# A change to a kernel

A Trainium2 kernel in raw Bass. Each change is traced through the code before it is run; then its result is given, and at the end why.

## The inputs

From the reference program:

~~~python
kernel_name = 'mk_xattn_ffn_d2_seqx_r8_9b742b'
~~~

The reference program's inputs, by name, type and shape:

~~~text
x: float32 [128, 64, 128]
ctx_1024: float32 [128, 64, 128]
mask_SxS2_ik0: int32 [64, 64]
mask_Bx1x1xS2_if1: int32 [128, 1, 1, 64]
L0_xattn_Wq: float32 [128, 128]
L0_xattn_bq: float32 [128]
L0_xattn_Wk: float32 [128, 128]
L0_xattn_bk: float32 [128]
L0_xattn_Wv: float32 [128, 128]
L0_xattn_bv: float32 [128]
L0_xattn_Wo: float32 [128, 128]
L0_xattn_bo: float32 [128]
L0_ffn_Wr: float32 [8, 128]
L0_ffn_Wqkv: float32 [8, 128, 384]
L0_ffn_Wo: float32 [8, 128, 128]
L1_xattn_sa_wq: float32 [128, 128]
L1_xattn_sa_bq: float32 [128]
L1_xattn_sa_wk: float32 [128, 128]
L1_xattn_sa_bk: float32 [128]
L1_xattn_sa_wv: float32 [128, 128]
L1_xattn_sa_bv: float32 [128]
L1_xattn_sa_wo: float32 [128, 128]
L1_xattn_sa_bo: float32 [128]
L1_xattn_ca_wq: float32 [128, 128]
L1_xattn_ca_bq: float32 [128]
L1_xattn_ca_wk: float32 [128, 128]
L1_xattn_ca_bk: float32 [128]
L1_xattn_ca_wv: float32 [128, 128]
L1_xattn_ca_bv: float32 [128]
L1_xattn_ca_wo: float32 [128, 128]
L1_xattn_ca_bo: float32 [128]
L1_xattn_ff_w1: float32 [128, 512]
L1_xattn_ff_b1: float32 [512]
L1_xattn_ff_w2: float32 [512, 128]
L1_xattn_ff_b2: float32 [128]
L1_xattn_g1: float32 [128]
L1_xattn_b1: float32 [128]
L1_xattn_g2: float32 [128]
L1_xattn_b2: float32 [128]
L1_xattn_g3: float32 [128]
L1_xattn_b3: float32 [128]
L1_ffn_router_w: float32 [16, 128]
L1_ffn_bias: float32 [16]
L1_ffn_gate_w: float32 [16, 128, 128]
L1_ffn_up_w: float32 [16, 128, 128]
L1_ffn_down_w: float32 [16, 128, 128]
L1_ffn_sh_gate_w: float32 [128, 256]
L1_ffn_sh_up_w: float32 [128, 256]
L1_ffn_sh_down_w: float32 [256, 128]
~~~

## The kernel

This version passes the check below. Parts that the changes do not touch are left out, as marked.

~~~python
from contextlib import ExitStack
import numpy as np
import concourse.bass as bass
from concourse import mybir
F32 = mybir.dt.float32
BF16 = mybir.dt.bfloat16
I32 = mybir.dt.int32
F32R = mybir.dt.float32r
ALU = mybir.AluOpType
ACT = mybir.ActivationFunctionType
AX = mybir.AxisListType
P = 128
D = 128
S = 64
# ... lines 15 to 17 left out
TILES = 4
GB = 2 * TILES
TOK = TILES * P
NG = BATCH // GB
# ... lines 22 to 27 left out
COLS = {}
_at = 0
for _n, _w in [("a0", ATTN_W), ("ident", P), ("headmask", 4), ("a1", ATTN_W), ("a2", ATTN_W),
               ("g1", D), ("b1", D), ("g2", D), ("b2", D), ("g3", D), ("b3", D), ("ff2b", D),
# ... lines 32 to 38 stand in the diff
FIRST = COLS["a1"][0]
class Signals:
    def __init__(self, nc, prefix):
        self.nc, self.prefix, self.taken = nc, prefix, []
    def __enter__(self):
        return self
    def __exit__(self, *_):
# ... lines 46 to 51 left out
class Layer:
    def __init__(self, C, a, at):
        self.a, self.at = a, at
# ... lines 55 to 70 left out
    def own(self, g):
        return g - self.at
def in_layers(eng, layers, prep, step):
    prep(0, 0, layers[0])
    last = len(layers) * NG - 1
    for n, L in enumerate(layers):
        if n == 0:
            step(L.at, 0, True, L, None, L)
        else:
            step(L.at, 0, False, L, layers[n - 1], L)
        with eng.Fori(0, NG // 2 - 1) as i:
            for s in (1, 0):
                step(i * 2 + (L.at + 2 - s), s, False, L, L, L)
        step(L.at + NG - 1, 1, False, L, L, layers[n + 1] if n + 1 < len(layers) else None)
def attention_phase(nc, ps, C, x_res, y_res, x_in, ctx_in, key_mask, run, ahead=(), setup=None):
    load_x = 0 in run
    post_norm = 0 not in run
    layers = [Layer(C, a, n * NG) for n, a in enumerate(run)]
    crossing = [L for L in layers if L.cross]
    a = run[0]
    with ExitStack() as ctx:
        def sb(name, shape, dt=F32):
            return ctx.enter_context(nc.sbuf_tensor(f"{name}{a}", shape, dt))
        sem = ctx.enter_context(Signals(nc, f"a{a}_"))
# ... lines 95 to 98 left out
        qd = sb("qd", [P, 2, TOK])
        kblk = sb("kblk", [P, 2, GB, HQ, S])
        vblk = sb("vblk", [P, 2, GB, HH, 32])
        srcT = sb("srcT", [P, TOK])
# ... lines 103 to 112 left out
        on = sb("on", [P, 2, 2, D])
        onT = sb("onT", [P, 2, 2 * P])
        if crossing:
            ctxT = sb("ctxT", [P, 2, TOK])
# ... lines 117 to 136 left out
        x_loaded = [sem(f"x_loaded{s}_") for s in (0, 1)]
        c_loaded = [sem(f"c_loaded{s}_") for s in (0, 1)]
        m_loaded = [sem(f"m_loaded{s}_") for s in (0, 1)]
# ... lines 140 to 145 left out
        xn_ready = sem("xn_ready")
# ... lines 147 to 193 left out
        def _(sp):
            def loads(g, s):
# ... lines 196 to 199 left out
                if crossing:
                    sp.dma_start(ctxT[:, s], ctx_in[:, bass.ds(g * TOK, TOK)]).then_inc(c_loaded[s], 16)
# ... lines 202 to 204 left out
            for L in crossing:
                if L.a == 0:
                    sp.dma_start(pk[:, 0:FIRST], setup["pack_in"][:, 0:FIRST]).then_inc(pack_loaded, 16)
                loads(0, 0)
                loads(1, 1)
                if L.a == 0:
                    sp.dma_start(pk[:, FIRST:PACK], setup["pack_in"][:, FIRST:PACK]).then_inc(rest_loaded, 16)
# ... lines 212 to 214 left out
                for buffer, array, loaded_ahead in ahead:
                    sp.dma_start(buffer, array).then_inc(loaded_ahead, 16)
                with sp.Fori(0, NG // 2 - 1) as i:
                    for s in (0, 1):
                        sp.wait_ge(prep_ready, nth(i * 2 + (L.at + s), NP, L.nr("v")))
                        sp.sem_inc(passed, 1)
                        if L.a == 2:
                            sp.wait_ge(kmask_bias, nth(i * 2 + s))
                            sp.sem_inc(passed, 1)
                        loads(i * 2 + (s + 2), s)
        @block.gpsimd
        def _(pool):
            def rows_of(L, g):
                return tiles_of(x_res if L.a == 0 else y_res, L.own(g))
            def inputs_of(L, g, s, two_before):
# ... lines 230 to 235 left out
                else:
# ... lines 237 to 239 left out
                    nc.gpsimd.tensor_copy(xn[:, s], rows_of(L, g)).then_inc(xn_ready, 1)
            def with_bias(L, g, s, first):
                if L.a == 1:
                    pool.wait_ge(xn_ready, nth(g))
# ... lines 244 to 252 left out
                    nc.gpsimd.tensor_tensor(sd2[:, m, :], mv2[:, m, :, 1], C["half"][:, 0:2], ALU.pow
                                            ).then_inc(std2, 1)
# ... lines 255 to 280 left out
        def _(act):
            def norm_apply(L, g, s, two_before):
# ... lines 283 to 291 left out
                last.then_inc(xn_ready, 1)
# ... lines 293 to 370 left out
        def _(dve):
            def norm_stats(L, g, s):
                if not L.pre_norm:
                    return
                if load_x:
                    dve.wait_ge(x_loaded[s], loaded(L, g, s))
                for t in range(TILES):
                    last = nc.vector.bn_stats(stats[:, t, :], tiles_of(x_res, L.own(g), t, 1))
                last.then_inc(stats_done, 1)
                dve.wait_ge(stats_done, nth(g))
                dve.sem_inc(passed, 1)
                for t in range(TILES):
                    last = nc.vector.bn_aggr(mv[:, t, :], stats[:, t, :])
                last.then_inc(moments, 1)
                dve.wait_ge(moments, nth(g))
                nc.vector.tensor_scalar(negmean[:, :], mv[:, :, 0], -1.0, None, ALU.mult)
                nc.vector.tensor_scalar(veps[:, :], mv[:, :, 1], EPS, None, ALU.add).then_inc(var_eps, 1)
# ... lines 388 to 425 left out
            def residual(L, g, s, m):
# ... lines 427 to 430 left out
                xs = xb[:, s, 2 * m:2 * m + 2, :]
                if not L.post_norm:
                    nc.vector.tensor_tensor(tiles_of(x_res, L.own(g), 2 * m, 2), pr, xs, ALU.add).then_inc(resid_done, 1)
                    return
                nc.vector.tensor_tensor(t1[:, m], pr, xs, ALU.add).then_inc(resid_done, 1)
# ... lines 436 to 539 left out
        def _(pe):
            def prep_slot(L, g, s, v, start):
# ... lines 542 to 554 left out
                if what == "xT":
                    pe.wait_ge(xn_ready, nth(g))
# ... lines 557 to 569 left out
            def scores(L, g, s, u):
# ... lines 571 to 576 left out
                if L.a == 1:
                    for hf in (0, 1):
                        for w, rows in strips:
                            for b in (0, 1):
                                nc.tensor.matmul(outs[w][64 * b:64 * b + 64, :], C["identb"][rows, hf, :],
                                                 C["qmask"][rows, hf, :].unsqueeze(1).broadcast_to((32, 2 * HQ, S)),
                                                 start=hf == 0, stop=False)
                if L.a == 2:
                    for w, rows in strips:
                        for b in (0, 1):
                            km = kmb[rows, s].rearrange("p (t b) k -> p b t k", b=2)[:, b, 2 * m:2 * m + 2]
                            nc.tensor.matmul(outs[w][64 * b:64 * b + 64, :], C["oneb"][rows, :],
                                             km.unsqueeze(2).broadcast_to((32, 2, HQ, S)), start=True, stop=False)
                for t in (0, 1):
                    for w, rows in strips:
                        for b in (0, 1):
                            n = 2 * (2 * m + t) + b
                            last = nc.tensor.matmul(outs[w][64 * b:64 * b + 64, t * HQ * S:(t + 1) * HQ * S],
                                                    qd[rows, s, n * S:(n + 1) * S],
                                                    kblk[rows, s, n].rearrange("p h k -> p (h k)"),
# ... lines 597 to 646 left out
            def step(g, s, first, of, before, after):
                for v in range(UNITS):
# ... lines 649 to 659 left out
                    if of.a == 0 and not after and v == 2:
# ... lines 661 to 665 left out
                    if after:
                        prep_slot(after, g + 1, 1 - s, v, False)
# ... lines 668 to 671 left out
                if not after:
# ... lines 673 to 696 left out
def tiles_of(t, g, k=0, n=TILES):
    return t[:, bass.ds(g * TILES + k, n), :]
def across(row, n):
    return row.unsqueeze(1).broadcast_to((P, n, D))
# ... lines 701 to 708 stand in the diff
NT = [tiles_at_most(c) for c in range(len(CHUNKS))]
# ... lines 710 to 717 stand in the diff
        def sb(name, shape, dt=F32):
            return ctx.enter_context(nc.sbuf_tensor("late_" + name, shape, dt))
        sem = ctx.enter_context(Signals(nc, "late_"))
        w1 = C["ff1"].rearrange("p (c n) -> p c n", c=F)
# ... lines 722 to 724 left out
        yT = sb("yT", [P, 2, TOK])
        hT = sb("hT", [P, F, TOK])
# ... lines 727 to 744 left out
        YB = [ps[:, i, :] for i in (4, 5)]
# ... lines 746 to 751 left out
        xnT = sb("xnT", [P, TOK])
        ex = sb("ex", [P, NG * TILES * E])
        BT = max(hi - lo for lo, hi in BATCHES) * TILES
# ... lines 755 to 770 left out
        CT = max(hi - lo for lo, hi in CHUNKS) * TILES
# ... lines 772 to 782 left out
        tid_i = sb("tid_i", [P, NTT], I32)
        is_group = sb("is_group", [P, NTT, EG])
        slot = sb("slot", [P, 2, CT])
        slot_i = sb("slot_i", [P, 2, NG * TILES], I32)
        shared = sb("shared", [P, 3, SH, D])
        s_gate_hi = sb("s_gate_hi", [P, SH, D], F32R)
        s_gate_lo = sb("s_gate_lo", [P, SH, D], F32R)
        s_up_hi = sb("s_up_hi", [P, SH, D], F32R)
        s_up_lo = sb("s_up_lo", [P, SH, D], F32R)
        raw = sb("raw", [P, 2, 2, GE, D])
        down = sb("down", [P, 2, GE, D])
        gate_hi = sb("gate_hi", [P, 2, GE, D], F32R)
        gate_lo = sb("gate_lo", [P, 2, GE, D], F32R)
        up_hi = sb("up_hi", [P, 2, GE, D], F32R)
        up_lo = sb("up_lo", [P, 2, GE, D], F32R)
        x_hi = sb("x_hi", [P, 2, TOK], F32R)
        x_lo = sb("x_lo", [P, 2, TOK], F32R)
        XR = 2
        rows = sb("rows", [P, XR, TILES, RW])
        w16 = sb("w16", [P, TILES, GE, EG])
        w4 = sb("w4", [P, 3, TILES, GE])
        sg = hT[:, 0:2]
        act_ = [hT[:, 2], hT[:, 3], yT[:, 0]]
        acc = yb
        fetched = [zb, sb("fetched1", [P, 2, TILES, D])]
# ... lines 808 to 816 left out
        summed = sem("summed")
# ... lines 818 to 831 left out
        xn_ready = sem("xn_ready")
        xT_ready = sem("xT_ready")
        xT_copied = sem("xT_copied")
# ... lines 835 to 842 left out
        sent_off = [sem(f"sent_off{c}_") for c in range(len(CHUNKS))]
        rows_loaded = [sem(f"rows_loaded{i}_") for i in range(XR)]
        w_loaded = [sem(f"w_loaded{i}_") for i in (0, 1)]
        down_loaded = [sem(f"down_loaded{i}_") for i in (0, 1)]
        w_high = sem("w_high")
        w_split = sem("w_split")
        rows_turned = sem("rows_turned")
# ... lines 850 to 852 left out
        x_split = sem("x_split")
        g_ready = sem("g_ready")
        u_ready = sem("u_ready")
        silu_done = sem("silu_done")
        act_ready = sem("act_ready")
        y_ready = sem("y_ready")
        weighed = sem("weighed")
        stored = [sem(f"stored{s}_") for s in (0, 1)]
# ... lines 861 to 877 stand in the diff
        def _(sp):
            for i, array in enumerate((gate_in, up_in, down_in)):
                sp.dma_start(shared[:, i], array[:, 0:SH, :]).then_inc(sh_loaded, 16)
            sp.wait_ge(zero_set, 1)
            for c, n in enumerate(NT):
                sp.dma_start(sent[c].rearrange("(n p t) w -> p n (t w)", p=P, t=TILES),
                             rows[:, 0].rearrange("p t w -> p (t w)").unsqueeze(1).broadcast_to((P, n, TILES * RW))
                             ).then_inc(zeroed, 16)
            def slots_of(arrays, tile):
                c = chunk_of(tile)
                at = (tile - FROM[c]) * TOK
                return arrays[c][at:at + TOK, :].rearrange("(p t) d -> p t d", t=TILES)
            def experts_of(tile):
                if tile in FROM:
                    sp.wait_ge(placing, (chunk_of(tile) + 1) * NS)
                e = sp.value_load(tid_i[0:1, tile:tile + 1], min_val=0, max_val=EG - 1)
                return bass.ds(e * GE + SH, GE)
            def load_weights(tile):
                if tile >= 2:
                    sp.wait_ge(w_split, tile)
                here = experts_of(tile)
                sp.dma_start(raw[:, tile % 2, 0], gate_in[:, here, :]).then_inc(w_loaded[tile % 2], 16)
# ... lines 900 to 906 stand in the diff
                if tile in FROM:
                    lo, hi = CHUNKS[c]
                    sp.wait_ge(sent_off[c], 16 * 2 * (hi - lo) * TILES)
                if tile == 0:
                    sp.wait_ge(zeroed, 32)
                if tile >= XR:
# ... lines 913 to 918 stand in the diff
            for tile in (0, 1):
                load_rows(tile)
            load_weights(2)
            load_rows(2)
            for tile in range(NTT + 1):
                if tile + 3 < NTT:
                    if tile == FROM[1]:
                        load_rows(tile + 2)
                    if chunk_of(tile) == chunk_of(tile + 3):
                        load_rows(tile + 3)
                    load_weights(tile + 3)
# ... lines 930 to 947 stand in the diff
                if g >= 2:
                    pool.wait_ge(summed, g - 1)
                nc.gpsimd.tensor_tensor(yb[:, g % 2], rows_of(y_res, g), across(C["ff2b"], TILES), ALU.add
                                        ).then_inc(yb_ready, 1)
            def norm_power(g):
                s = g % 2
                pool.wait_ge(moments, nth(g))
                if g >= 2:
                    pool.wait_ge(xn_ready, g - 1)
# ... lines 957 to 964 left out
            def relu_step(g):
                s = g % 2
                pool.wait_ge(r_moments, nth(g))
                nc.gpsimd.tensor_tensor(sd[:, :], r_mv[:, :, 1], C["half"][:, 0:TILES], ALU.pow).then_inc(root_done, 1)
# ... lines 969 to 980 left out
            def split_shared():
                pool.wait_ge(w_high, 1)
                nc.gpsimd.tensor_tensor(s_gate_lo[:, :, :], shared[:, 0], s_gate_hi[:, :, :], ALU.subtract)
                nc.gpsimd.tensor_tensor(s_up_lo[:, :, :], shared[:, 1], s_up_hi[:, :, :], ALU.subtract
                                        ).then_inc(w_split, 1)
            def split_weights(tile):
                s = tile % 2
                pool.wait_ge(w_high, tile + 2)
                nc.gpsimd.tensor_tensor(gate_lo[:, s], raw[:, s, 0], gate_hi[:, s], ALU.subtract)
                nc.gpsimd.tensor_tensor(up_lo[:, s], raw[:, s, 1], up_hi[:, s], ALU.subtract).then_inc(w_split, 1)
            def send(c, at, n):
                lo, hi = CHUNKS[c]
                if at == 0:
                    pool.wait_ge(placing, (c + 1) * NS)
                    pool.wait_ge(xn_ready, hi)
                    pool.wait_ge(zeroed, 32)
                for t in range(lo * TILES + at, min(lo * TILES + at + n, hi * TILES)):
                    for j in (0, 1):
                        nc.gpsimd.indirect_dma_start(sent[c], bass.IndirectOffsetOnAxis(slot_i[:, j, t:t + 1], 0), xw[:, t, :],
                                                     None).then_inc(sent_off[c], 16)
            def fetch(g):
                s = g % 2
                if g >= 2:
                    pool.wait_ge(both_added, g - 1)
                c = 0 if g < CHUNKS[0][1] else 1
                if g == CHUNKS[c][0]:
                    for b in (0, 1):
                        pool.wait_ge(stored[b], tiles_stored(FROM[c] + NT[c], b))
                for j in (0, 1):
                    for t in range(TILES):
                        at = g * TILES + t
                        nc.gpsimd.indirect_dma_start(fetched[s][:, j, t, :], None, done[c],
                                                     bass.IndirectOffsetOnAxis(slot_i[:, j, at:at + 1], 0)
                                                     ).then_inc(fetched_here[s], 16)
            nc.gpsimd.memset(rows[:, 0], 0.0).then_inc(zero_set, 1)
            biased_rows(0)
            for g in range(NG):
# ... lines 1018 to 1036 stand in the diff
        def _(act):
            def copy_yT(g):
                act.wait_ge(yT_ready, nth(g))
                nc.scalar.copy(yT[:, g % 2], XB).then_inc(yT_copied, 1)
            def normal_rows(g):
# ... lines 1042 to 1044 left out
                for t in range(TILES):
                    at = g * TILES + t
                    last = nc.scalar.activation(xw[:, at:at + 1, 0:D], x_res[:, at:at + 1, :], ACT.Identity,
                                                bias=nmr[:, g % 2, t:t + 1], scale=rstd[:, g % 2, t:t + 1])
                last.then_inc(xn_ready, 1)
            def copy_xT(g):
                act.wait_ge(xT_ready, nth(g))
                nc.scalar.copy(xnT[:, :], XB).then_inc(xT_copied, 1)
# ... lines 1053 to 1056 left out
            def relu_step(g):
# ... lines 1058 to 1064 left out
                behind_relu(g)
            def behind_relu(g):
                if 0 <= g - 3 < NG:
                    normal_rows(g - 3)
                if 0 <= g - 4 < NG:
                    route_exp(g - 4)
                if 0 <= g - 3 < NG:
                    copy_xT(g - 3)
            def copy_counts(c):
                lo, hi = CHUNKS[c]
                n = EG * (hi - lo) * TILES
                act.wait_ge(counted, c + 1)
                if c > 0:
                    act.wait_ge(placing, c * NS)
                nc.scalar.copy(total_t[:, 0:n], TOTAL[:, 0:n])
                nc.scalar.copy(rank_s[:, 0:n], RANK[:, 0:n]).then_inc(counts_read, 1)
            def high_shared():
                act.wait_ge(sh_loaded, 48)
                nc.scalar.copy(s_gate_hi[:, :, :], shared[:, 0])
                nc.scalar.copy(s_up_hi[:, :, :], shared[:, 1]).then_inc(w_high, 1)
            def high_weights(tile):
# ... lines 1086 to 1092 stand in the diff
                act.wait_ge(rows_turned, n + 1)
                if n >= 2:
                    act.wait_ge(u_ready, jobs(n - 1))
                nc.scalar.copy(x_hi[:, n % 2], XB).then_inc(x_high, 1)
            def silu(k):
                act.wait_ge(g_ready, k + 1)
                nc.scalar.activation(sg[:, k % 2], GB_[k % 2], ACT.Silu).then_inc(silu_done, 1)
# ... lines 1100 to 1106 stand in the diff
                    act.wait_ge(weighed, k)
                for t in range(TILES):
                    last = nc.scalar.activation(acc[:, tile % 2, t:t + 1, :],
                                                YB[k % 2].rearrange("p (t d) -> p t d", d=D)[:, t:t + 1], ACT.Copy,
                                                scale=w4[:, tile % 3, t, 0:1])
                last.then_inc(weighed, 1)
            copy_yT(0)
            for g in range(NG):
# ... lines 1115 to 1144 stand in the diff
                if g >= 1:
                    pe.wait_ge(yT_copied, g)
                if g - 4 > 0:
                    pe.wait_ge(xT_copied, g - 4)
# ... lines 1149 to 1156 stand in the diff
                for t in range(TILES):
                    last = nc.tensor.transpose(XB[:, t * P:(t + 1) * P], xw[:, g * TILES + t, 0:D], ident)
                last.then_inc(xT_ready, 1)
            def logits(g):
# ... lines 1161 to 1167 stand in the diff
                                            start=True, stop=True)
                last.then_inc(logits_ready, 1)
            def count(c, seen):
                lo, hi = CHUNKS[c]
                pe.wait_ge(routing, NR * (sum(b[1] <= hi for b in BATCHES) - 1) + 17)
                pe.wait_ge(exp_done, seen)
                n = EG * (hi - lo) * TILES
                chosen = gin[:, lo * TILES:hi * TILES, :].rearrange("p t g -> p (t g)")
                nc.tensor.matmul(RANK[:, 0:n], C["tri"], chosen, start=True, stop=True)
                nc.tensor.matmul(TOTAL[:, 0:n], C["ones"], chosen, start=True, stop=True).then_inc(counted, 1)
            def relu_step(g):
# ... lines 1179 to 1185 left out
                if g >= 4:
                    logits(g - 4)
                if g >= 2:
                    pe.wait_ge(summed, g - 1)
# ... lines 1190 to 1196 left out
                if g >= 3:
                    turn_tokens(g - 3)
            def product(out, hi, lo, n):
                nc.tensor.matmul(out, hi, x_lo[:, n % 2], start=True, stop=False)
# ... lines 1201 to 1249 stand in the diff
                                                shared[:, 2, j], start=(j == 0), stop=(j == SH - 1))
                last.then_inc(y_ready, 1)
# ... lines 1252 to 1286 stand in the diff
            def add_to_x(g):
                dve.wait_ge(zb_done, nth(g))
                xs = rows_of(x_res, g)
                V.tensor_tensor(xs, zb[:, g % 2], xs, ALU.add).then_inc(x_done, 1)
            def relu_step(g):
# ... lines 1292 to 1295 left out
                V.tensor_tensor(t1[:, :, :], OUTB[g % 2].rearrange("p (t d) -> p t d", d=D), yb[:, g % 2], ALU.add
                                ).then_inc(summed, 1)
                dve.wait_ge(summed, nth(g))
# ... lines 1299 to 1305 left out
                if g >= 1:
                    add_to_x(g - 1)
                    norm_stats(g - 1)
# ... lines 1309 to 1315 left out
            def norm_stats(g):
                s = g % 2
                dve.wait_ge(x_done, nth(g))
                for t in range(TILES):
                    last = V.bn_stats(stats[:, t, :], x_res[:, g * TILES + t, :])
                last.then_inc(stats_done, 1)
                dve.wait_ge(stats_done, g + 1)
                if g >= 2:
                    dve.wait_ge(nmr_done, g - 1)
                for t in range(TILES):
                    last = V.bn_aggr(mv[:, s, t, :], stats[:, t, :])
                last.then_inc(moments, 1)
            def pairs(t, k):
                return t.rearrange("p (n c) -> p n c", c=2)[:, :, k]
            def route(b, parts):
                lo, hi = BATCHES[b]
# ... lines 1332 to 1339 left out
                def of_groups(t):
                    return t[:, 0:ne].rearrange("p (n c) -> p n c", c=GE)
# ... lines 1342 to 1392 left out
                if 3 in parts:
# ... lines 1394 to 1400 left out
                    V.tensor_tensor(of_groups(part), of_groups(biased), chosen.unsqueeze(2).broadcast_to((P, ng, GE)),
                                    ALU.mult).then_inc(routing, 1)
                if 4 in parts:
                    dve.wait_ge(routing, before(18))
                    V.tensor_tensor(of_groups(ggt), of_groups(part), not_chosen.unsqueeze(2).broadcast_to((P, ng, GE)),
# ... lines 1406 to 1430 left out
                if 7 in parts:
# ... lines 1432 to 1440 left out
                    V.scalar_tensor_tensor(xw[:, tiles, D:RW], t16(w), 2.5, a_tile(winv), ALU.mult, ALU.mult
                                           ).then_inc(routing, 1)
            def find_slots(c, parts):
                lo, hi = CHUNKS[c]
# ... lines 1445 to 1454 left out
                mine = slice(FROM[c], FROM[c] + NT[c])
                if 0 in parts:
# ... lines 1457 to 1470 left out
                    V.tensor_tensor_scan(endt[:, :], C["four_ones"], ntiles[:, :], 0.0, ALU.mult, ALU.add
# ... lines 1472 to 1475 left out
                    V.tensor_scalar(ntiles[:, :], startt[:, :], float(TOK), 0.0, ALU.mult, ALU.add
# ... lines 1477 to 1508 left out
            def low_rows(n):
                dve.wait_ge(x_high, n + 1)
                V.tensor_tensor(x_lo[:, n % 2], XB, x_hi[:, n % 2], ALU.subtract).then_inc(x_split, 1)
            def own_weights(tile):
                if tile in FROM:
                    dve.wait_ge(placing, (chunk_of(tile) + 1) * NS)
                dve.wait_ge(rows_loaded[tile % XR], 16 * (tile // XR + 1))
                if tile >= 1:
                    dve.wait_ge(w4_ready, tile)
                V.tensor_tensor(w16[:, :, :, :], rows[:, tile % XR, :, D:RW].rearrange("p t (g e) -> p t e g", g=EG),
                                is_group[:, tile].unsqueeze(1).unsqueeze(1).broadcast_to((P, TILES, GE, EG)), ALU.mult
# ... lines 1520 to 1614 stand in the diff
    NB = 2 * GT
    N = BATCH // NB
    ASCALE = float(D) ** -0.5
    with ExitStack() as ctx:
        def sb(name, shape, dt=F32):
            return ctx.enter_context(nc.sbuf_tensor("ch_" + name, shape, dt))
        sem = ctx.enter_context(Signals(nc, "ch_"))
# ... lines 1622 to 1638 left out
        count = sb("count", [P, 4 * S])
# ... lines 1640 to 1673 left out
        xn_ready = sem("xn_ready")
# ... lines 1675 to 1705 left out
        def tiles(g, k=0, n=GT):
            return x_res[:, bass.ds(g * GT + k, n), :]
# ... lines 1708 to 1720 left out
        def _(pool):
# ... lines 1722 to 1742 left out
        def _(pe):
            def transpose4(out, tiles4, width=P):
                for n, t in enumerate(tiles4):
# ... lines 1746 to 1750 left out
            def make_xT(g):
                pe.wait_ge(xn_ready, nth(g))
# ... lines 1753 to 1892 left out
        def _(act):
# ... lines 1894 to 1986 left out
        def _(dve):
# ... lines 1988 to 1999 left out
            def norm_apply(g):
# ... lines 2001 to 2006 left out
                last.then_inc(xn_ready, 1)
            def choose(g, s, part):
# ... lines 2009 to 2034 left out
                if part == 3:
# ... lines 2036 to 2038 left out
                    V.tensor_tensor_scan(count[:, :], C["resetmask"], chosen[:, :], 0.0, ALU.mult, ALU.add).then_inc(choosing, 1)
                    dve.wait_ge(choosing, nth(g, NC, 10))
                    V.tensor_tensor(slot[:, :], count[:, :], chosen[:, :], ALU.mult).then_inc(choosing, 1)
# ... lines 2042 to 2080 left out
            def add_out(g):
                for n in (0, 1):
                    dve.wait_ge(out_ready, nth(g, 2, n))
                    xs = tiles(g, 4 * n, 4)
# ... lines 2085 to 2118 left out
def build(nc, x_in, ctx_in, q_mask, key_mask, pack_in, wqkv_in, woe_in, gate_in, up_in, down_in, out):
    with ExitStack() as ctx:
        def sb(name, shape, dt=F32):
            return ctx.enter_context(nc.sbuf_tensor(name, shape, dt))
        ps = ctx.enter_context(nc.psum_tensor("ps", [P, 8, 512], F32))
        pack = sb("pack", [P, PACK])
        x_res = sb("x_res", [P, NG * TILES, D])
        C = {"pack": pack}
        for n, (at, w) in COLS.items():
# ... lines 2128 to 2133 left out
        C["half"] = sb("half", [P, 8])
# ... lines 2135 to 2148 left out
        xw = rows_in[:, :].rearrange("p (t w) -> p t w", w=RW)
# ... lines 2150 to 2153 left out
def kernel(**inputs):
# ... lines 2155 to 2158 left out
    def put(name, v, off=0):
        v = np.asarray(v, np.float32)
        v = v.reshape(v.shape[0], -1)
        at = COLS[name][0] + off
# ... lines 2163 to 2180 left out
    row = np.arange(P)
# ... lines 2182 to 2218 left out
~~~

## The check

Each version is built for the chip and then run in the instruction-level simulator with its race detector on. The run must end, and the outputs must be finite and agree with the reference within bounds. A version can fail by a data race, a semaphore race, a deadlock, NaN or inf, wrong values, a read of memory that it has not written, or a refusal by the build. The simulator fills memory that was never written with NaN and refuses most reads of bytes that still belong to an earlier tile.

## Change 1, to the kernel above

~~~diff
--- before.py
+++ after.py
@@ -32,7 +32,7 @@
                ("negmask", P), ("kiota", 64), ("resetmask", 256), ("trig", P), ("wr", 32),
                ("ff1", 4 * D), ("ff1b", 4), ("ff2", 4 * D), ("router", 16), ("rbias", 64),
                ("ereset", 384), ("glowmask", 16), ("ident4", 2 * S), ("tri", P), ("multiples", 16), ("tileno", 32),
-               ("four_ones", 4), ("treset0", 80), ("treset1", 176)]:
+               ("four_ones", 4), ("treset0", 160), ("treset1", 96)]:
     COLS[_n] = (_at, _w)
     _at += _w
 PACK = _at
@@ -701,8 +701,8 @@
 E, SH = 16, 2
 EG, GE = 4, 4
 RW = D + E
-CHUNKS = ((0, 5), (5, NG))
-BATCHES = ((0, 5), (5, 10), (10, NG))
+CHUNKS = ((0, 10), (10, NG))
+BATCHES = ((0, 4), (4, 8), (8, 10), (10, NG))
 def tiles_at_most(c):
     lo, hi = CHUNKS[c]
     return (2 * (hi - lo) * TOK + EG * (TOK - 1)) // TOK
@@ -710,8 +710,9 @@
 FROM = [0, NT[0]]
 NTT = sum(NT)
 PER_GROUP = [(hi - lo) * TILES * P // TOK for lo, hi in CHUNKS]
-ROUTE0, COUNT_AT, SLOTS0, SEND_AT, SENDS = (8, 9, 10, 11), 10, 11, 12, 3
-ROUTE1, COUNT1_AT, SLOTS1, SEND1_AT, FETCH_AT = (0, 1, 2, 3), 2, 4, 5, 15
+ROUTE_A, ROUTE_B = (7, 8, 9, 10), (11, 12, 13, 14)
+REST_AT, ROUTE_D_AT, COUNT1_AT, FIRST_SPLIT = 4, 8, 13, 8
+SLOTS1, SEND1_AT, SENDS1, FETCH_AT = 1, 2, 3, FROM[1] + 2
 def late_phase(nc, ps, C, x_res, xw, y_res, gate_in, up_in, down_in, sent, done, out):
     F = 4
     with ExitStack() as ctx:
@@ -861,17 +862,17 @@
         fetched_here = [sem(f"fetched_here{s}_") for s in (0, 1)]
         first_added = sem("first_added")
         both_added = sem("both_added")
-        row_summed = sem("row_summed")
-        out_stored = [sem(f"out_stored{s}_") for s in (0, 1)]
+        shared_added = sem("shared_added")
+        out_stored = sem("out_stored")
         block = ctx.enter_context(nc.Block())
         def rows_of(t, g):
             return t[:, g * TILES:(g + 1) * TILES]
         def chunk_of(tile):
             return 0 if tile < FROM[1] else 1
         def jobs(n):
-            return GE * n if n <= NTT else GE * NTT + SH * (n - NTT)
+            return SH * n if n <= NG else SH * NG + GE * (n - NG)
         def results(n):
-            return GE * n if n <= NTT else GE * NTT + (n - NTT)
+            return n if n <= NG else NG + GE * (n - NG)
         def tiles_stored(n, s):
             return 16 * ((n - s + 1) // 2)
         @block.sync
@@ -900,7 +901,7 @@
                 sp.dma_start(raw[:, tile % 2, 1], up_in[:, here, :]).then_inc(w_loaded[tile % 2], 16)
             def load_down(tile):
                 if tile >= 2:
-                    sp.wait_ge(y_ready, results(tile - 1))
+                    sp.wait_ge(y_ready, results(NG + tile - 1))
                 sp.dma_start(down[:, tile % 2], down_in[:, experts_of(tile), :]).then_inc(down_loaded[tile % 2], 16)
             def load_rows(tile):
                 c = chunk_of(tile)
@@ -913,6 +914,10 @@
                     sp.wait_ge(rows_turned, tile - XR + 1)
                     sp.wait_ge(w4_ready, tile - XR + 1)
                 sp.dma_start(rows[:, tile % XR], slots_of(sent, tile)).then_inc(rows_loaded[tile % XR], 16)
+            def store_rows(g):
+                sp.wait_ge(both_added, g + 1)
+                sp.dma_start(out[g * TOK:(g + 1) * TOK, :].rearrange("(t p) d -> p t d", p=P), rows_of(x_res, g)
+                             ).then_inc(out_stored, 16)
             for tile in (0, 1):
                 load_weights(tile)
                 load_down(tile)
@@ -930,18 +935,16 @@
                 if 0 < tile and tile + 1 < NTT:
                     load_down(tile + 1)
                 if tile > 0:
-                    sp.wait_ge(weighed, results(tile))
+                    sp.wait_ge(weighed, GE * tile)
                     sp.dma_start(slots_of(done, tile - 1), acc[:, (tile - 1) % 2]).then_inc(stored[(tile - 1) % 2], 16)
                 if tile + 1 == FROM[1]:
                     load_rows(tile + 1)
                     load_rows(tile + 2)
-            for g in range(NG):
-                s = (NTT + g) % 2
-                sp.wait_ge(row_summed, g + 1)
-                sp.dma_start(out[g * TOK:(g + 1) * TOK, :].rearrange("(t p) d -> p t d", p=P), acc[:, s]
-                             ).then_inc(out_stored[s], 16)
-            for s in (0, 1):
-                sp.wait_ge(out_stored[s], 16 * (NG // 2))
+                if 0 <= tile - FETCH_AT - 2 < CHUNKS[0][1]:
+                    store_rows(tile - FETCH_AT - 2)
+            for g in range(NTT + 1 - FETCH_AT - 2, NG):
+                store_rows(g)
+            sp.wait_ge(out_stored, 16 * NG)
         @block.gpsimd
         def _(pool):
             def biased_rows(g):
@@ -1018,19 +1021,18 @@
                 relu_step(g)
                 if g == 2:
                     split_shared()
-                if g >= SEND_AT:
-                    send(0, SENDS * (g - SEND_AT), SENDS)
             norm_power(NG - 1)
-            send(0, SENDS * (NG - SEND_AT), 4 * NG)
+            half = (CHUNKS[0][1] - CHUNKS[0][0]) * TILES // 2
+            send(0, 0, half)
             split_weights(0)
+            send(0, half, half)
             for tile in range(NTT):
                 if tile + 1 < NTT:
                     split_weights(tile + 1)
                 if SEND1_AT <= tile < FROM[1] - 1:
-                    n = -(-(CHUNKS[1][1] - CHUNKS[1][0]) * TILES // (FROM[1] - 1 - SEND1_AT))
-                    send(1, n * (tile - SEND1_AT), n)
-                if tile >= FETCH_AT and (tile - FETCH_AT) % 2 == 0 and (tile - FETCH_AT) // 2 < CHUNKS[0][1]:
-                    fetch((tile - FETCH_AT) // 2)
+                    send(1, SENDS1 * (tile - SEND1_AT), SENDS1)
+                if 0 <= tile - FETCH_AT < CHUNKS[0][1]:
+                    fetch(tile - FETCH_AT)
             for g in range(*CHUNKS[1]):
                 fetch(g)
         @block.scalar
@@ -1086,7 +1088,7 @@
                 s = tile % 2
                 act.wait_ge(w_loaded[s], 32 * (tile // 2 + 1))
                 if tile >= 2:
-                    act.wait_ge(u_ready, jobs(tile - 1))
+                    act.wait_ge(u_ready, jobs(NG + tile - 1))
                 nc.scalar.copy(gate_hi[:, s], raw[:, s, 0])
                 nc.scalar.copy(up_hi[:, s], raw[:, s, 1]).then_inc(w_high, 1)
             def high_rows(n):
@@ -1100,7 +1102,7 @@
             def weigh_first(tile):
                 k = tile * GE
                 act.wait_ge(w4_ready, tile + 1)
-                act.wait_ge(y_ready, k + 1)
+                act.wait_ge(y_ready, NG + k + 1)
                 if tile >= 2:
                     act.wait_ge(stored[tile % 2], tiles_stored(tile - 1, tile % 2))
                 if k >= 1:
@@ -1115,30 +1117,31 @@
                 relu_step(g)
                 if g == 1:
                     high_shared()
-                if g == COUNT_AT:
+            high_rows(0)
+            for g in range(NG):
+                for j in range(SH):
+                    silu(SH * g + j)
+                    if j == 0:
+                        high_rows(g + 1)
+                if g == 0:
                     copy_counts(0)
-            for g in range(NG, NG + 4):
-                behind_relu(g)
-            high_weights(0)
-            high_rows(0)
+                if REST_AT <= g < REST_AT + 4:
+                    behind_relu(NG + g - REST_AT)
+                if g == FIRST_SPLIT:
+                    high_weights(0)
+                if g == COUNT1_AT:
+                    copy_counts(1)
             for tile in range(NTT):
                 for e in range(GE):
-                    silu(tile * GE + e)
+                    silu(SH * NG + tile * GE + e)
                     if e == 1 and tile + 1 < NTT:
                         high_weights(tile + 1)
-                    if e == 2 and tile + 1 != FROM[1]:
-                        high_rows(tile + 1)
+                    if e == 2 and tile + 1 < NTT and tile + 1 != FROM[1]:
+                        high_rows(NG + tile + 1)
                     if e == 3:
                         weigh_first(tile)
-                if tile == COUNT1_AT:
-                    copy_counts(1)
                 if tile + 1 == FROM[1]:
-                    high_rows(tile + 1)
-            for g in range(NG):
-                for j in range(SH):
-                    silu(jobs(NTT + g) + j)
-                    if j == 0 and g + 1 < NG:
-                        high_rows(NTT + g + 1)
+                    high_rows(NG + tile + 1)
         @block.tensor
         def _(pe):
             def turn_y(g):
@@ -1149,8 +1152,10 @@
                 for t in range(TILES):
                     last = nc.tensor.transpose(XB[:, t * P:(t + 1) * P], y_res[:, g * TILES + t, :], ident)
                 last.then_inc(yT_ready, 1)
-            def turn_tokens(g):
+            def turn_tokens(g, turned=0):
                 pe.wait_ge(yT_copied, min(g + 5, NG))
+                if turned:
+                    pe.wait_ge(x_split, turned)
                 if g >= 1:
                     pe.wait_ge(xT_copied, g)
                 pe.wait_ge(xn_ready, nth(g))
@@ -1161,7 +1166,7 @@
                 pe.wait_ge(xT_copied, nth(g))
                 if g >= 1:
                     pe.wait_ge(exp_done, g)
-                if g > COUNT_AT - 4:
+                if g >= NG - 4:
                     pe.wait_ge(counts_read, 1)
                 for t in range(TILES):
                     last = nc.tensor.matmul(LOGITS[:, t * E:(t + 1) * E], xnT[:, t * P:(t + 1) * P], C["router"],
@@ -1201,49 +1206,56 @@
                 nc.tensor.matmul(out, lo, x_hi[:, n % 2], start=False, stop=False)
                 return nc.tensor.matmul(out, hi, x_hi[:, n % 2], start=False, stop=True)
             def turn_rows(n):
-                if n == 0:
-                    pe.wait_ge(xT_copied, NG)
+                if n <= REST_AT + 1:
+                    pe.wait_ge(xT_copied, NG - 3)
                 else:
+                    pe.wait_ge(xT_copied, min(NG - 3 + n - REST_AT - 1, NG))
+                if n > 0:
                     pe.wait_ge(x_split, n)
-                if n < NTT:
-                    pe.wait_ge(rows_loaded[n % XR], 16 * (n // XR + 1))
+                tile = n - NG
+                if tile < 0:
+                    pe.wait_ge(xn_ready, n + 1)
+                else:
+                    pe.wait_ge(rows_loaded[tile % XR], 16 * (tile // XR + 1))
                 for t in range(TILES):
-                    row = rows[:, n % XR, t, 0:D] if n < NTT else xw[:, (n - NTT) * TILES + t, 0:D]
+                    row = rows[:, tile % XR, t, 0:D] if tile >= 0 else xw[:, n * TILES + t, 0:D]
                     last = nc.tensor.transpose(XB[:, t * P:(t + 1) * P], row, ident)
                 last.then_inc(rows_turned, 1)
-            def products(n, k, e):
+            def products(n, e):
+                k = jobs(n) + e
+                tile = n - NG
                 if e == 0:
                     pe.wait_ge(x_split, n + 1)
-                    if n < NTT:
-                        pe.wait_ge(w_split, n + 2)
+                    pe.wait_ge(w_split, max(tile, -1) + 2)
                 if k >= 2:
                     pe.wait_ge(act_ready, k - 1)
-                if n < NTT:
-                    gh, gl, uh, ul = (w[:, n % 2, e] for w in (gate_hi, gate_lo, up_hi, up_lo))
+                if tile >= 0:
+                    gh, gl, uh, ul = (w[:, tile % 2, e] for w in (gate_hi, gate_lo, up_hi, up_lo))
                 else:
                     gh, gl, uh, ul = (w[:, e] for w in (s_gate_hi, s_gate_lo, s_up_hi, s_up_lo))
                 product(GB_[k % 2], gh, gl, n).then_inc(g_ready, 1)
                 product(UB[k % 2], uh, ul, n).then_inc(u_ready, 1)
             def expert_rows(k):
                 tile, e = k // GE, k % GE
-                pe.wait_ge(act_ready, k + 1)
+                job = SH * NG + k
+                pe.wait_ge(act_ready, job + 1)
                 if e == 0:
                     pe.wait_ge(down_loaded[tile % 2], 16 * (tile // 2 + 1))
                 if k < 2:
-                    pe.wait_ge(summed, NG)
+                    pe.wait_ge(shared_added, NG)
                 else:
                     pe.wait_ge(weighed, k - 1)
                 for t in range(TILES):
-                    last = nc.tensor.matmul(YB[k % 2][:, t * D:(t + 1) * D], act_[k % 3][:, t * P:(t + 1) * P],
+                    last = nc.tensor.matmul(YB[k % 2][:, t * D:(t + 1) * D], act_[job % 3][:, t * P:(t + 1) * P],
                                             down[:, tile % 2, e], start=True, stop=True)
                 last.then_inc(y_ready, 1)
             def shared_rows(g):
-                k = jobs(NTT + g)
+                k = SH * g
                 pe.wait_ge(act_ready, k + SH)
                 if g < 2:
-                    pe.wait_ge(weighed, GE * NTT)
+                    pe.wait_ge(summed, NG)
                 else:
-                    pe.wait_ge(row_summed, g - 1)
+                    pe.wait_ge(shared_added, g - 1)
                 for t in range(TILES):
                     for j in range(SH):
                         last = nc.tensor.matmul(YB[g % 2][:, t * D:(t + 1) * D], act_[(k + j) % 3][:, t * P:(t + 1) * P],
@@ -1252,35 +1264,36 @@
             turn_y(0)
             for g in range(NG):
                 relu_step(g)
-                if g == COUNT_AT:
-                    count(0, g - 3)
-            for g in range(NG, NG + 4):
-                logits(g - 4)
-                if g - 3 < NG:
-                    turn_tokens(g - 3)
             turn_rows(0)
+            for g in range(NG):
+                for j in range(SH):
+                    products(g, j)
+                    if j == 0:
+                        turn_rows(g + 1)
+                        if g >= 1:
+                            shared_rows(g - 1)
+                if g == 0:
+                    count(0, NG - 4)
+                if REST_AT <= g < REST_AT + 4:
+                    logits(NG - 4 + g - REST_AT)
+                    if g < REST_AT + 3:
+                        turn_tokens(NG - 3 + g - REST_AT, g + 2)
+                if g == COUNT1_AT:
+                    count(1, NG)
             for tile in range(NTT):
                 for e in range(GE):
                     k = tile * GE + e
-                    products(tile, k, e)
+                    products(NG + tile, e)
+                    if k == 0:
+                        shared_rows(NG - 1)
                     if k >= 2:
                         expert_rows(k - 2)
-                    if e == 1 and tile + 1 != FROM[1]:
-                        turn_rows(tile + 1)
-                if tile == COUNT1_AT:
-                    count(1, NG)
+                    if e == 1 and tile + 1 < NTT and tile + 1 != FROM[1]:
+                        turn_rows(NG + tile + 1)
                 if tile + 1 == FROM[1]:
-                    turn_rows(tile + 1)
+                    turn_rows(NG + tile + 1)
             expert_rows(NTT * GE - 2)
             expert_rows(NTT * GE - 1)
-            for g in range(NG):
-                for j in range(SH):
-                    products(NTT + g, jobs(NTT + g) + j, j)
-                    if j == 0 and g + 1 < NG:
-                        turn_rows(NTT + g + 1)
-                    if j == 0 and g >= 1:
-                        shared_rows(g - 1)
-            shared_rows(NG - 1)
         @block.vector
         def _(dve):
             V = nc.vector
@@ -1520,95 +1533,89 @@
                                 ).then_inc(w4_partly, 1)
                 dve.wait_ge(w4_partly, tile + 1)
                 if tile >= 3:
-                    dve.wait_ge(weighed, results(tile - 2))
+                    dve.wait_ge(weighed, GE * (tile - 2))
                 V.tensor_reduce(w4[:, tile % 3], w16[:, :, :, :], AX.X, ALU.add).then_inc(w4_ready, 1)
-            def product(k, need):
+            def product(k):
                 dve.wait_ge(u_ready, k + 1)
                 dve.wait_ge(silu_done, k + 1)
-                if need > 0:
-                    dve.wait_ge(y_ready, need)
+                if k >= 3:
+                    dve.wait_ge(y_ready, need(k))
                 V.tensor_tensor(act_[k % 3], UB[k % 2], sg[:, k % 2], ALU.mult).then_inc(act_ready, 1)
             def weigh(k):
                 tile, e = k // GE, k % GE
                 if e == 0:
                     return
-                dve.wait_ge(y_ready, k + 1)
+                dve.wait_ge(y_ready, NG + k + 1)
                 dve.wait_ge(weighed, k)
                 y = YB[k % 2].rearrange("p (t d) -> p t d", d=D)
                 for t in range(TILES):
                     last = V.scalar_tensor_tensor(acc[:, tile % 2, t], y[:, t], w4[:, tile % 3, t, e:e + 1],
                                                   acc[:, tile % 2, t], ALU.mult, ALU.add)
                 last.then_inc(weighed, 1)
-            def add_fetched(g, rows_, after):
+            def add_shared(g):
+                dve.wait_ge(y_ready, g + 1)
+                xs = rows_of(x_res, g)
+                V.tensor_tensor(xs, YB[g % 2].rearrange("p (t d) -> p t d", d=D), xs, ALU.add).then_inc(shared_added, 1)
+            def need(k):
+                old = k - 3
+                return old // SH + 1 if old < SH * NG else NG + old - SH * NG + 1
+            def add_fetched(g):
                 s = g % 2
+                xs = rows_of(x_res, g)
                 dve.wait_ge(fetched_here[s], 16 * 2 * TILES * (g // 2 + 1))
-                if after:
-                    dve.wait_ge(*after)
-                V.tensor_tensor(rows_, rows_, fetched[s][:, 0], ALU.add).then_inc(first_added, 1)
+                dve.wait_ge(shared_added, NG)
+                V.tensor_tensor(xs, xs, fetched[s][:, 0], ALU.add).then_inc(first_added, 1)
                 dve.wait_ge(first_added, g + 1)
-                V.tensor_tensor(rows_, rows_, fetched[s][:, 1], ALU.add).then_inc(both_added, 1)
-            def shared_sum(g):
-                n = NTT + g
-                s = n % 2
-                dve.wait_ge(y_ready, results(n + 1))
-                if g < 2:
-                    dve.wait_ge(stored[s], tiles_stored(NTT, s))
-                else:
-                    dve.wait_ge(out_stored[s], 16 * (g // 2))
-                y = YB[g % 2].rearrange("p (t d) -> p t d", d=D)
-                if g < CHUNKS[0][1]:
-                    dve.wait_ge(both_added, CHUNKS[0][1])
-                    V.tensor_tensor(acc[:, s], y, rows_of(x_res, g), ALU.add).then_inc(row_summed, 1)
-                else:
-                    add_fetched(g, rows_of(x_res, g), None)
-                    dve.wait_ge(both_added, g + 1)
-                    V.tensor_tensor(acc[:, s], y, rows_of(x_res, g), ALU.add).then_inc(row_summed, 1)
+                V.tensor_tensor(xs, xs, fetched[s][:, 1], ALU.add).then_inc(both_added, 1)
             for g in range(NG):
                 relu_step(g)
-                for i, at in enumerate(ROUTE0):
-                    if g == at:
+                for i in range(4):
+                    if g == ROUTE_A[i]:
                         route(0, (2 * i, 2 * i + 1))
-                if g == SLOTS0:
+                    if g == ROUTE_B[i]:
+                        route(1, (2 * i, 2 * i + 1))
+                if g == NG - 2:
+                    route(2, (0, 1, 2, 3))
+            low_rows(0)
+            for g in range(NG):
+                for j in range(SH):
+                    product(SH * g + j)
+                    if j == 0:
+                        low_rows(g + 1)
+                if g == 0:
+                    route(2, (4, 5, 6, 7))
                     find_slots(0, (0, 1, 2))
-            add_to_x(NG - 1)
-            norm_stats(NG - 1)
-            route(1, range(8))
-            low_rows(0)
+                if g == 1:
+                    add_to_x(NG - 1)
+                    norm_stats(NG - 1)
+                if g >= 1:
+                    add_shared(g - 1)
+                if ROUTE_D_AT <= g < ROUTE_D_AT + 8:
+                    route(3, (g - ROUTE_D_AT,))
             own_weights(0)
             for tile in range(NTT):
                 for e in range(GE):
                     k = tile * GE + e
                     if k >= 3:
                         weigh(k - 3)
-                    product(k, k - 2)
-                    if e == 2 and tile + 1 != FROM[1]:
-                        low_rows(tile + 1)
+                    product(SH * NG + k)
+                    if k == 0:
+                        add_shared(NG - 1)
+                    if e == 2 and tile + 1 < NTT and tile + 1 != FROM[1]:
+                        low_rows(NG + tile + 1)
                     if e == 0 and tile + 1 < NTT and tile + 1 != FROM[1]:
                         own_weights(tile + 1)
-                    for i, at in enumerate(ROUTE1):
-                        if e == 1 and tile == at:
-                            route(2, (2 * i, 2 * i + 1))
                 if tile == SLOTS1:
                     find_slots(1, (0, 1, 2))
                 if tile + 1 == FROM[1]:
-                    low_rows(tile + 1)
+                    low_rows(NG + tile + 1)
                     own_weights(tile + 1)
-                if tile > FETCH_AT and (tile - FETCH_AT) % 2 == 0 and (tile - FETCH_AT) // 2 <= CHUNKS[0][1]:
-                    g = (tile - FETCH_AT) // 2 - 1
-                    add_fetched(g, rows_of(x_res, g), None)
+                if 0 <= tile - FETCH_AT - 1 < CHUNKS[0][1]:
+                    add_fetched(tile - FETCH_AT - 1)
             for k in range(GE * NTT - 3, GE * NTT):
                 weigh(k)
-            for g in range(NG):
-                for j in range(SH):
-                    k = jobs(NTT + g) + j
-                    old = k - 3
-                    need = old + 1 if old < GE * NTT else results(NTT + (old - GE * NTT) // SH + 1)
-                    product(k, need)
-                    if j == 0 and g + 1 < NG:
-                        low_rows(NTT + g + 1)
-                if g >= 1:
-                    shared_sum(g - 1)
-            shared_sum(NG - 1)
+            for g in range(NTT - FETCH_AT - 1, NG):
+                add_fetched(g)
 def choice_phase(nc, ps, C, x_res, wqkv, woe, w_loaded):
     E, KC = 8, 8
     GT = 8
~~~

### Trace

1. The hunks in order:
- Constants: `treset0`/`treset1` widths, CHUNKS, BATCHES, the route, count and fetch positions.
- Semaphores and counters: `row_summed` gives way to `shared_added`, `out_stored` becomes one semaphore, `jobs`/`results` put shared work first.
- SP: `load_down` count, new `store_rows`, store schedule, `weighed` count.
- Pool: send and fetch places.
- ACT: `high_weights` count, `weigh_first` count, shared loop moved ahead of the tiles.
- PE: `turn_tokens`, `logits`, `turn_rows`, `products`, `expert_rows`, `shared_rows`, loop order (XB, GB_, UB, YB).
- DVE: `weighed` count, `product`, `add_shared`, `need`, `add_fetched`, loop order (x_res, act_, w4).

2. Sizes. Old treset1 = 176 = EG*(NG-5)*TILES gives NG = 16. New widths are 4*10*4 = 160 and 4*6*4 = 96, total still 256, so `PACK` stays. NT[0] = (10240+2044)//512 = 23 and NT[1] = (6144+2044)//512 = 15. NTT = 38 as before, FROM = [0, 23], FETCH_AT = 25. CT falls from 44 to 40 and BT stays 24, so SBUF does not grow. RANK needs 160 columns against 176 before. How the treset contents are filled is left out.

3. Does the count of chunk 0 see finished routing? `count(0, NG - 4)` waits for routing NR*2+17 and exp_done 12. Route 2 parts 0 to 3 run on DVE at g=14. Part 4 starts with `before(18)`, so 17 is reached inside those parts. ACT relu steps up to 15 give route_exp(11), which is 12 exps. `logits(12)` waits for counts_read 1 before touching the logits again. Chunk 1 waits for NR*3+17, with part 3 at DVE g=11 and the count at PE g=13. Both close.

4. XB is now shared by late tokens and shared rows. At PE g=4, `turn_rows(5)` is followed by `turn_tokens(13, 6)`, which waits for x_split 6, meaning low_rows(5) is done; low_rows itself waits for x_high 6. At g=5, `turn_rows(6)` waits for xT_copied min(13+6-5, 16) = 14, which is the copy of group 13. n=7 waits for 15 and n=8 for 16. At g=6 the token turn is group 15 with x_split 8. No reader of XB is overtaken.

5. Does the start of the shared loop hang? Pool's `norm_power(15)` waits for moments 16 (DVE, g=1) and xn_ready 15 at `g - 1` arithmetic.

6. Correction to step 5: `xn_ready, g - 1` with g=15 is 14, given by normal_rows(13) on ACT at g=4. That ACT step follows silu(9), which needs only PE products(4,1). Pool then sends the first half and waits in split_weights(0) for w_high 2, set by ACT at g=8. high_weights(0) needs w_loaded[0] 32, whose loads need placing NS from DVE at g=0. The second half of the sends then brings sent_off[0] to 16*2*40 = 1280, and SP loads tile 0 rows before PE's turn_rows(16) at g=15. No cycle appears.

7. YB and the aliases. `shared_rows(0)` waits for summed 16. From g=2 it waits for shared_added g-1. Expert k=0 and 1 wait for shared_added 16. `silu(0)` writes hT[:, 0] after g_ready 1. The Trainium skill (TensorE page) states matmuls complete in program order, so PE's reads of hT are over. `need(k)`: k=3 gives 0//2+1 = 1; k=35 gives old=32, 16+0+1 = 17, expert 0. These counts agree.

8. `rows_turned` is incremented by each `turn_rows(n)`, and n now runs over 16 shared groups first. Tile t is turned at n = 16+t, so its finish is rows_turned 17+t. ACT follows this: `act.wait_ge(rows_turned, n + 1)` with `high_rows(NG + tile + 1)`. Does SP? `load_rows` still has `sp.wait_ge(rows_turned, tile - XR + 1)` as an unchanged line. For tile 2 it asks for 1, for tile 3 it asks for 2, for tile 22 it asks for 21. Values 1 and 2 are met by shared groups 0 and 1.

9. Does the second wait, `w4_ready, tile - XR + 1`, cover PE's read? Tile 2 overwrites rows[:, 0]. w4_ready 1 comes from own_weights(0), issued on DVE after low_rows(16) at g=15. That one waited for x_high 17, which needs rows_turned 17. So the read of tile 0 is finished: closed.

10. Tile 3 overwrites rows[:, 1]. w4_ready 2 comes from own_weights(1), which DVE issues at tile 0, e=0, after product(32) and add_shared(15). The latter waits for y_ready 16, from shared_rows(15), which PE issues right after products(16, 0). PE's read of rows[:, 1], `turn_rows(NG + 1)`, stands at e=1, behind products(16, 1). low_rows(17) comes on DVE only at e=2. Thus w4_ready 2 says nothing about that transpose.

11. Does SP's own order help? SP at loop tile 0 calls `load_rows(3)` directly after load_rows(2) (chunk_of(0) == chunk_of(3)). Since load_rows(1) the waits are w_split 2 (load_weights(2)), w4_ready 1 and rows_turned 1. w_split 2 is Pool's split of tile 0, unrelated to turning tile 1. sent_off is tested only at tiles in FROM. So the DMA into rows[:, 1] and PE's transposes of rows[:, 1] have no order between them. The same holds at middle tiles: load_rows(13) waits for rows_turned 12 and w4_ready 12; turning tile 11 is rows_turned 28, while own_weights(11) is at DVE tile 10, e=0, ahead of PE's e=1 turn.

12. Remaining places. `weighed, GE * tile` equals 4 per tile, as DVE's and ACT's four increments give. `out_stored` ends at 16*16 = 256. store_rows inside the loop covers tile 27 to 38, groups 0 to 9 and no more, while the tail begins at 38+1-27 = 12. Groups 10 and 11: the guard is `< CHUNKS[0][1]` = 10, so tiles 37 and 38 store nothing. Groups 10 and 11 would never be stored, and the final wait for 256 would see 14*16 = 224.

13. Check of step 12: the loop is `for tile in range(NTT + 1)`, last tile 38, with 38-25-2 = 11, refused by the guard. The DVE tail starts at 38-25-1 = 12 as well, its loop guard stopping at group 9 (tile 35). add_fetched(10) and (11) are likewise skipped. DVE's add_fetched(12) waits for `first_added, 13`, which reaches only 11. That is a late hang, at the end of the run, after every tile.

14. Two faults stand: unordered access to `rows` from tile 3 on, and a certain stall in the tail. The race is met early, at the first expert tile, where the detector sees the load and the transposes without an ordering wait. The hang needs the run to get to its last groups, unless the build searches for it. The forecast is a data race on `rows`, with the stall second.

Verdict before the run: it fails with a data race (chance of passing: 2 in 100).

### Result

The version failed with a data race.

~~~text
RaceCondition: Single-core race (core 0)
WRITE(late_rows) without proper synchronization with prior op READ(late_rows) which is PE instruction #9639, but this WRITE is only synchronized with PE instructions through #9632. The current op is SDMA packets on HWDGE queue of SP (qSPDynamicHW) engines 0,1,2,3,4,5,6,7,8,9,10,11,12,13,14,15 (#88 on engine 0).
Prior Instruction I-13728 :  PE Matmult wait:S[late_rows_loaded1_]>=16 out=[dt.float32@ps_set+3072:[[4096, 128], [1, 128]]] in=[dt.float32@pack_set+643:[[5637, 128], [1, 128]], dt.float32@late_rows_set+576:[[1152, 128], [1, 128]]] start_tensor_calc=True stop_tensor_calc=True is_transpose=True tile_size=(128, 128) tile_position=(0, 0) 
Current Instruction I-8227 :  SP DMACopy wait:S[late_w4_ready]>=2 out=[dt.float32@late_rows_set+576:[[1152, 128], [1, 576]]] in=[dt.float32@sent0_set+221184:[[576, 128], [1, 576]]] queue=qSPDynamicHW mode=Copy oob_is_err=True cce_op=AluOpType.bypass single_packet=False ant_dge_precooked=True  update:S[late_rows_loaded1_]+=16
~~~

## Trying a fix

Steps 8, 10 and 11 found it: the current op is the SP load of tile 3 into `rows[:, 1]`, holding only `w4_ready` 2, while PE #9639 still transposes tile 1. The unchanged `rows_turned` wait needs NG added. Steps 12 and 13 found the second fault, skipped groups 10 and 11.

~~~diff
--- before.py
+++ after.py
@@ -912,5 +912,5 @@
                     sp.wait_ge(zeroed, 32)
                 if tile >= XR:
-                    sp.wait_ge(rows_turned, tile - XR + 1)
+                    sp.wait_ge(rows_turned, NG + tile - XR + 1)
                     sp.wait_ge(w4_ready, tile - XR + 1)
                 sp.dma_start(rows[:, tile % XR], slots_of(sent, tile)).then_inc(rows_loaded[tile % XR], 16)
@@ -943,5 +943,5 @@
                 if 0 <= tile - FETCH_AT - 2 < CHUNKS[0][1]:
                     store_rows(tile - FETCH_AT - 2)
-            for g in range(NTT + 1 - FETCH_AT - 2, NG):
+            for g in range(*CHUNKS[1]):
                 store_rows(g)
             sp.wait_ge(out_stored, 16 * NG)
@@ -1615,5 +1615,5 @@
             for k in range(GE * NTT - 3, GE * NTT):
                 weigh(k)
-            for g in range(NTT - FETCH_AT - 1, NG):
+            for g in range(*CHUNKS[1]):
                 add_fetched(g)
 def choice_phase(nc, ps, C, x_res, wqkv, woe, w_loaded):
~~~

Tile 3 now waits for `rows_turned` 18, raised by the transposes of tile 1, which need no later load, so no cycle should arise. Both tails start at group 10, as Pool's fetches do, so `first_added` runs on without a gap and `out_stored` reaches 256. The risk left lies in lines not shown, such as the filling of `treset0` and the routing temporaries under four batches. A pass is likely, not certain. Chance of passing: 77 in 100.

The patched version passed the check.

The run bears out the forecast: no data race on `rows`, and the tails end. Before the patch the load of tile 3 did not hold only `w4_ready` 2: it had also waited for `rows_turned` 2, but the turn of shared group 1 already gives that count. The patched version was not run on a chip. The first hunk cures the race: the load must wait for that transpose, so only an unsafe overlap goes. The two tail hunks cure the stall that the code shows; no run tested either alone. `FETCH_AT = FROM[1] + 4` would also start both tails at group 10.

## Why change 1 failed

A write into a reused slot must be ordered after the reads of every engine, and a count identifies work only by its place among all increments. Before the change the tiles were turned first, so the unchanged count did mean the tile leaving the slot. The Trainium skill (the architecture overview) says engines synchronise only through semaphores and calls unsynced access a real hazard, so a chip would be exposed too; whether the load would actually overtake there is not run.

For the second fault: the tails started at 12, which follows from the length of the loops, while the guard had ended the loops' work at group 9.

The trace in hindsight. The forecast was right, and steps 8, 10 and 11 decided it.

Step 12, "covers tile 27 to 38": the guard admits 27 to 36, as that step itself goes on to find. Its "would see 14*16 = 224" is not reached: SP stops in `store_rows(12)`, waiting for `both_added` 13 after 10 stores.

Step 13, "waits for `first_added, 13`, which reaches only 11": DVE stops earlier, at `fetched_here[0]` 896. Pool's `fetch(12)` waits for `both_added` 11 while it stands at 10, leaving 768; `first_added` stays at 10.

Step 5's unfinished 15 was corrected to 14 in step 6. No run showed the tail stall.

To carry over. When a change alters how many increments of a semaphore come before some work, recompute every wait on that semaphore, unchanged lines included, and check that the waits before a write together cover every reader of the buffer, directly or through other engines. Where a guarded loop hands over to a tail, check that the tail starts at the first item that the loop leaves.
